# A change to a kernel

A Trainium2 kernel in raw Bass. Each change is traced through the code before it is run; then its result is given, and at the end why.

## The inputs

From the reference program:

~~~python
kernel_name = 'mk_xattn_ffn_d2_seqx_r8_0dfbd4'
~~~

The reference program's inputs, by name, type and shape:

~~~text
x: float32 [4, 256, 256]
ctx_2048: float32 [4, 256, 256]
L0_ffn_router_w: float32 [32, 256]
L0_ffn_router_b: float32 [32]
L0_ffn_gate_w: float32 [32, 192, 256]
L0_ffn_up_w: float32 [32, 192, 256]
L0_ffn_down_w: float32 [32, 256, 192]
L0_ffn_shared_gate_w: float32 [192, 256]
L0_ffn_shared_up_w: float32 [192, 256]
L0_ffn_shared_down_w: float32 [256, 192]
L1_xattn_gamma: float32 []
L1_ffn_gate_w: float32 [8, 256]
L1_ffn_w1: float32 [8, 176, 256]
L1_ffn_w2: float32 [8, 176, 256]
L1_ffn_w3: float32 [8, 256, 176]
L1_ffn_sw1: float32 [352, 256]
L1_ffn_sw2: float32 [352, 256]
L1_ffn_sw3: float32 [256, 352]
~~~

## The kernel

This version passes the check below. Parts that the changes do not touch are left out, as marked.

~~~python
from contextlib import ExitStack
import numpy as np
import concourse.bass as bass
from concourse import mybir
ALU = mybir.AluOpType
ACT = mybir.ActivationFunctionType
AX = mybir.AxisListType
F32 = mybir.dt.float32
F16 = mybir.dt.float16
BF16 = mybir.dt.bfloat16
I32 = mybir.dt.int32
U32 = mybir.dt.uint32
P = 128
LN_EPS = 1e-5
FP8_MAX = 448.0
ACT_EPS = 1e-4
W_EPS = 1e-6
ROUTED_SCALE = 1.8
BUFS = 4
EARLY = 9
HEAD = 32
class Moe:
    def __init__(self, name, E, K, half, shared, n_tok, unroll):
        self.name, self.E, self.K, self.J, self.S = name, E, K, half, shared
        most = (n_tok * K + (P - 1) * E) // P
        self.unroll = unroll
        self.tiles = -(-most // unroll) * unroll
        self.gu = 2 * 2 * 2 * half
def mk_xattn_ffn(nc, x, ctx, ctxT, router_w0, router_b0, w_gu0, w_dn0, gamma, router_w1, w_gu1, w_dn1, out):
    NT, _, H = x.shape
    C = H // P
    n_tok = NT * P
    NB = ctx.shape[0]
    HPT = P // HEAD
    nheads = NT * HPT
    SCALE = float(HEAD) ** -0.5
    L0 = Moe("m0", router_w0.shape[2], 4, w_dn0.shape[0], 1, n_tok, 16)
    L1 = Moe("m1", router_w1.shape[2], 2, w_dn1.shape[0], 2, n_tok, 8)
    for L in (L0, L1):
        L.stride = L.gu + 2 * H
    with ExitStack() as es:
        def sb(name, shape, dt=F32):
            return es.enter_context(nc.sbuf_tensor(name, shape, dt))
        def sem(name):
            return es.enter_context(nc.semaphore(name))
        bank = [es.enter_context(nc.psum_tensor(f"bank{i}", [P, 512], F32)) for i in range(8)]
        W_COLS = (L0.S + L0.E) * L0.stride
# ... lines 48 to 86 left out
        def routed(name, shape_of, dt=F32, rows=P):
            flat = sb(name, [rows, max(int(np.prod(shape_of(L))) for L in (L0, L1))], dt)
            for L in (L0, L1):
                shape = shape_of(L)
                v = flat[:, 0:int(np.prod(shape))]
                small[L.name][name] = v.rearrange("p (t k) -> p t k", t=shape[0]) if len(shape) == 2 else v
        routed("lg", lambda L: (NT, L.E))
        routed("m16", lambda L: (NT, L.E), BF16)
# ... lines 95 to 102 left out
        for n in ("cnt", "ntc", "endc"):
            routed(n, lambda L: (1,))
        routed("ntr", lambda L: (P,), BF16)
        routed("cmp", lambda L: (L.tiles,), BF16)
        routed("startb", lambda L: (L.E,))
        routed("tab", lambda L: (L.tiles,), U32)
        routed("te", lambda L: (L.tiles,), rows=1)
        routed("etab", lambda L: (L.tiles,), I32, rows=1)
        nm = sb("att_nm", [P, 4, 2])
        def part(at, cols):
            return arena[:, at:at + cols], at + cols
        LATE = 4
        late0 = (W_COLS // L0.stride - LATE) * L0.stride
        at = late0
        v_c, at = part(at, NB * C * H)
        c_c, at = part(at, NB * C * H)
        wq, at = part(at, NB * C * H // 2)
        assert at <= W_COLS
        wq = wq.bitcast(BF16).rearrange("p (b k n) -> p b k n", b=NB, k=C)
        v_x = xn[:].rearrange("p t h -> p (t h)")
        qx = ysb[:].rearrange("p s h -> p (s h)").bitcast(BF16)
        xqT = xg[:].rearrange("p s h -> p (s h)").bitcast(BF16).rearrange("p (t k m) -> p t k m", t=NT, k=C)
        L1_SCRATCH_AT, BACK_AT = 24000, 30000
        RS = {}
        for L, at in ((L0, late0), (L1, L1_SCRATCH_AT)):
            d = {}
            n = NT * L.K * L.E
            d["oh"], at0 = part(at, n)
            d["pr"], at0 = part(at0, n)
            d["base"], at0 = part(at0, NT * L.E)
            d["pos1"], at = part(at, NT * L.K * P // 2)
            d["til1"], at = part(at, NT * L.K * L.tiles // 2)
            at = max(at, at0)
            last = -(-(W_COLS - at) // L0.stride)
            d["xT"], at = part(at, NT * H)
            d["last"] = last
            d["xT"] = d["xT"].rearrange("p (t c m) -> p t c m", t=NT, c=C)
            d["oh"] = d["oh"].rearrange("p (t k e) -> p t k e", t=NT, k=L.K)
            d["pr"] = d["pr"].rearrange("p (t k e) -> p t k e", t=NT, k=L.K)
            d["base"] = d["base"].rearrange("p (t e) -> p t e", t=NT)
            d["pos1"] = d["pos1"].bitcast(F16).rearrange("p (a m) -> p a m", m=P)
            d["til1"] = d["til1"].bitcast(F16).rearrange("p (a m) -> p a m", m=L.tiles)
            assert at <= W_COLS
            RS[L.name] = d
        at = 0
        _, at = part(at, (L1.S + L1.E) * L1.stride)
        vT, at = part(at, NB * C * H)
        vT = vT.rearrange("p (b k n) -> p b k n", b=NB, k=C)
        k_sb, at = part(at, NT * H)
        k_sb = k_sb.rearrange("p (t n) -> p t n", t=NT)
        pr_sb, at = part(at, 4 * 2 * H)
        pT_sb, at = part(at, 2 * HPT * 2 * H)
        pr_sb = pr_sb.rearrange("p (b q k) -> p b q k", b=4, q=2)
        pT_sb = pT_sb.rearrange("p (b k q) -> p b k q", b=2 * HPT, k=2)
        inv_sb, at = part(at, H)
        att_sb, at = part(at, H)
        assert at <= L1_SCRATCH_AT
        c_x, at1 = part((L0.S + 2 * EARLY) * L0.stride, NT * H)
        assert at1 <= (L0.S + 3 * EARLY) * L0.stride
        back_rows = {}
        at = BACK_AT
        for L in (L0, L1):
            r, _ = part(at, NT * L.K * H)
            back_rows[L.name] = r.rearrange("p (t k h) -> p t k h", t=NT, k=L.K)
            assert at + NT * L.K * H <= W_COLS
        xn_d = {L.name: nc.dram_tensor(L.name + "_xn", (n_tok, H), F32, kind="Internal").ap() for L in (L0, L1)}
        ys_d = {L.name: nc.dram_tensor(L.name + "_ys", (L.tiles * P, H), F32, kind="Internal").ap() for L in (L0, L1)}
        batch_in = [sem(f"batch_in{b}") for b in range(NB)]
        ctxT_in = sem("ctxT_in")
        kv_in = [sem(f"kv_in{b}") for b in range(NB)]
        q_ready = sem("q_ready")
        small_in = sem("small_in")
        w_shared, w_early, w_late, w1_in = sem("w_shared"), sem("w_early"), sem("w_late"), sem("w1_in")
        consts = sem("consts")
        dve_step = sem("dve_step")
        pool_step = sem("pool_step")
        amc_ready, amcT_done, diag_ready, amb_done = (sem(n) for n in ("amc_ready", "amcT_done", "diag_ready", "amb_done"))
        c_mag, wq_ready, xq_ready, xqT_done, xqT_sb, xp_done, x1_ready = (
            sem(n) for n in ("c_mag", "wq_ready", "xq_ready", "xqT_done", "xqT_sb", "xp_done", "x1_ready"))
        rows_back = [sem(f"rows_back{t}") for t in range(NT)]
        rows_in = {L0.name: 16 * L0.K, L1.name: 16 * (L0.K + L1.K)}
        M = {}
        for L in (L0, L1):
            m = {n: sem(f"{L.name}_{n}") for n in (
                "xn_ready xn_stored rt_T rt_Tsb logits exp_in exp_out mask counts ntiles starts "
                "cmp owner table_e onehots tokens table idx_col idx_seen t_done xT_copied g_done "
                "sg_ready h_ready ht_done hT_copied d_done y_copied ").split()}
            m["xg_in"] = [sem(f"{L.name}_xg_in{i}") for i in range(BUFS)]
            m["y_stored"] = [sem(f"{L.name}_y_stored{i}") for i in range(BUFS)]
            m["early"] = {n: sem(f"{L.name}_early_{n}") for n in
                          "g_done evacuated h_ready ht_done hT_copied d_done y_copied added".split()}
            m["after"] = {n: sem(f"{L.name}_after_{n}") for n in
                          "g_done evacuated h_ready ht_done hT_copied d_done added".split()}
            M[L.name] = m
        x2_ready, s_done, nm_ready, p_raw, p_ready, tp_done, pT_ready, av_done, x3_ready = (
            sem(n) for n in ("x2_ready", "s_done", "nm_ready", "p_raw", "p_ready", "tp_done", "pT_ready", "av_done", "x3_ready"))
        inv_ready, att_ready = sem("inv_ready"), sem("att_ready")
        stats_ready, rstd_ready = sem("stats_ready"), sem("rstd_ready")
        out_ready, stored = sem("out_ready"), sem("stored")
        block = es.enter_context(nc.Block())
        def turns(eng, L, turn):
            n = L.tiles // L.unroll
            turn(0, 0, True, False)
            with eng.Fori(1, n - 1) as g:
                turn(g * L.unroll, g, False, False)
            turn((n - 1) * L.unroll, n - 1, False, True)
        every = {L.name: [(i, t) for i in range(L.S) for t in range(NT)] for L in (L0, L1)}
        n_early = {"m0": 5, "m1": 2}
        n_mid = {"m0": 3, "m1": 3}
        early_work = {n: every[n][:n_early[n]] for n in every}
        after_work = {n: every[n][n_early[n]:] for n in every}
        def inverse_deviation(engine, link, tiles, scale):
            a, b = tiles[0], tiles[-1] + 1
            h, r, w = ve[:, a:b], rstd[:, a:b], nt[:, a:b]
            link(engine.tensor_scalar(h, mv[:, a:b, 1], LN_EPS, -0.5 / scale ** 2, ALU.add, ALU.mult))
            link(engine.tensor_scalar(r.bitcast(I32), h.bitcast(I32), -0.5, float(0x5F3759DF - 2 ** 30 - 2 ** 22),
                                      ALU.mult, ALU.add))
            for _ in range(3):
                link(engine.tensor_tensor(w, h, r, ALU.mult))
                link(engine.tensor_tensor(w, w, r, ALU.mult))
                if engine is nc.vector:
                    link(engine.scalar_tensor_tensor(out=r, in0=w, scalar=1.5, in1=r, op0=ALU.add, op1=ALU.mult))
                else:
                    link(engine.tensor_scalar(w, w, 1.5, None, ALU.add))
                    link(engine.tensor_tensor(r, w, r, ALU.mult))
        by_pool = {5: ((4, 5), SCALE), 12: ((0, 1), 1.0), 14: ((6, 7), SCALE), 20: ((2, 3), 1.0), 28: ((4, 5), 1.0)}
        @block.sync
        def _(sp):
            for t in range(0, NT, 2):
                sp.dma_start(x_sb[:, t:t + 2, :], x[t:t + 2].rearrange("t p h -> p t h")).then_inc(batch_in[t // 2], 16)
            n0 = L0.S + L0.E
            def experts(L, a, b, w_gu, w_dn, done):
                w = arena[:, a * L.stride:b * L.stride].rearrange("p (e c) -> p e c", c=L.stride)
                sp.dma_start(w[:, :, 0:L.gu], w_gu[:, a:b, :]).then_inc(done, 16)
                sp.dma_start(w[0:L.J, :, L.gu:L.stride], w_dn[:, a:b, :]).then_inc(done, 16)
            def store_xn(L):
                m = M[L.name]
                sp.wait_ge(m["xn_ready"], NT)
                sp.dma_start(xn_d[L.name].rearrange("(t p) h -> p t h", p=P), xn[:]).then_inc(m["xn_stored"], 16)
            def store_tiles(L):
                m = M[L.name]
                def turn(base, group, first, last):
                    for j in range(L.unroll):
                        sp.wait_ge(m["y_copied"], base + j + 1)
                        b = j % BUFS
                        sp.dma_start(ys_d[L.name][bass.ds((base + j) * P, P), :], ysb[:, b, :]).then_inc(m["y_stored"][b], 16)
                turns(sp, L, turn)
                for b in range(BUFS):
                    sp.wait_ge(m["y_stored"][b], 16 * (L.tiles // BUFS))
            sp.wait_ge(ctxT_in, 16)
            experts(L0, 0, L0.S, w_gu0, w_dn0, w_shared)
            for i, a in enumerate(range(L0.S, n0 - LATE, EARLY)):
                if i == 2:
                    sp.wait_ge(xq_ready, 2)
                experts(L0, a, min(a + EARLY, n0 - LATE), w_gu0, w_dn0, w_early)
            store_xn(L0)
            last = RS["m0"]["last"]
            sp.wait_ge(M["m0"]["table"], 1)
            experts(L0, n0 - LATE, n0 - last, w_gu0, w_dn0, w_late)
            sp.wait_ge(M["m0"]["early"]["g_done"], n_early["m0"])
            sp.wait_ge(M["m0"]["after"]["g_done"], n_mid["m0"])
            experts(L0, n0 - last, n0, w_gu0, w_dn0, w_late)
            store_tiles(L0)
            sp.wait_ge(M["m0"]["d_done"], L0.tiles)
            for b in range(NB):
                sp.dma_start(k_sb[:, 2 * b:2 * b + 2, :], ctx[b].rearrange("(k p) n -> p k n", p=P)).then_inc(kv_in[b], 16)
                sp.dma_start(vT[:, b], ctxT[b].rearrange("(k p) n -> p k n", p=P)).then_inc(kv_in[b], 16)
            for t in range(NT):
                sp.wait_ge(rows_back[t], rows_in["m0"])
            cuts = [(L1.S + L1.E) * i // 3 for i in range(4)]
            for i in range(3):
                experts(L1, cuts[i], cuts[i + 1], w_gu1, w_dn1, w1_in)
            store_xn(L1)
            store_tiles(L1)
            for t in range(NT):
                sp.wait_ge(out_ready, t + 1)
                sp.dma_start(out[t], x_sb[:, t, :]).then_inc(stored, 16)
            sp.wait_ge(stored, 16 * NT)
        @block.gpsimd
        def _(pool):
            step = [0]
            def link(ins):
                step[0] += 1
                ins.then_inc(pool_step, 1)
                pool.wait_ge(pool_step, step[0])
            link(nc.gpsimd.memset(ident[:], 0.0))
            link(nc.gpsimd.memset(ident16[:], 0.0))
            link(nc.gpsimd.memset(ones16[:], 1.0))
            link(nc.gpsimd.memset(ones32[:], 1.0))
            for i in (ident, ident16):
                nc.gpsimd.affine_select(out=i[:], in_=i[:], compare_op=ALU.not_equal, fill=1.0, base=0,
                                        pattern=[[-1, P]], channel_multiplier=1).then_inc(consts, 1)
            nc.gpsimd.affine_select(out=tri16[:], in_=ones16[:], compare_op=ALU.is_gt, fill=0.0, base=0,
                                    pattern=[[1, P]], channel_multiplier=-1).then_inc(consts, 1)
            nc.gpsimd.affine_select(out=tri_in16[:], in_=ones16[:], compare_op=ALU.is_ge, fill=0.0, base=0,
                                    pattern=[[1, P]], channel_multiplier=-1).then_inc(consts, 1)
            for buf, pattern, rows in ((iota16, [[1, P]], 0), (iota_e, [[1, L0.E]], 0), (thr, [[P, NT]], 0),
                                       (tokid, [[P, NT]], 1)):
                nc.gpsimd.iota(buf[:], pattern, base=0, channel_multiplier=rows,
                               allow_small_or_imprecise_dtypes=True).then_inc(consts, 1)
            pool.wait_ge(c_mag, 1)
            link(nc.gpsimd.tensor_tensor(v_c, v_c, c_c, ALU.add))
            nc.gpsimd.tensor_tensor(wq.rearrange("p b k n -> p (b k n)"), v_c, c_c, ALU.subtract).then_inc(wq_ready, 1)
            def early_shared(L):
                q, work = M[L.name]["early"], early_work[L.name]
                for n in range(len(work) + 1):
                    if n < len(work):
                        pool.wait_ge(q["evacuated"], n + 1)
                        if n >= 2:
                            pool.wait_ge(q["ht_done"], n - 1)
                        nc.gpsimd.tensor_tensor(hh[:, n % 2, 0:2 * L.J], sg[:, n % 2, 0:2 * L.J], up[:, n % 2, 0:2 * L.J],
                                                ALU.mult).then_inc(q["h_ready"], 1)
                    if n >= 1:
                        t = work[n - 1][1]
                        pool.wait_ge(q["y_copied"], n)
                        nc.gpsimd.tensor_tensor(x_sb[:, t, :], x_sb[:, t, :], ysb[:, (n - 1) % 2, :],
                                                ALU.add).then_inc(q["added"], 1)
            def gathers(L):
                m, d = M[L.name], small[L.name]
                pool.wait_ge(m["xn_stored"], 16)
                pool.wait_ge(m["table"], 1)
                def turn(base, group, first, last):
                    for j in range(L.unroll):
                        s, b = base + j, j % BUFS
                        if not first or j >= BUFS:
                            pool.wait_ge(m["t_done"], s - BUFS + 1)
                        nc.gpsimd.tensor_copy(gidx[:, b:b + 1], d["tab"][:, bass.ds(s, 1)]).then_inc(m["idx_col"], 1)
                        pool.wait_ge(m["idx_col"], s + 1)
                        pool.sem_inc(m["idx_seen"], 1)
                        nc.gpsimd.indirect_dma_start(
                            out=xg[:, b, :], out_offset=None, in_=xn_d[L.name],
                            in_offset=bass.IndirectOffsetOnAxis(ap=gidx[:, b:b + 1], axis=0)).then_inc(m["xg_in"][b], 16)
                turns(pool, L, turn)
            def gather_back(L):
                m, d = M[L.name], small[L.name]
                for b in range(BUFS):
                    pool.wait_ge(m["y_stored"][b], 16 * (L.tiles // BUFS))
                for t in range(NT):
                    for k in range(L.K):
                        nc.gpsimd.indirect_dma_start(
                            out=back_rows[L.name][:, t, k, :], out_offset=None, in_=ys_d[L.name],
                            in_offset=bass.IndirectOffsetOnAxis(ap=d["back"][:, t, k:k + 1], axis=0)
                        ).then_inc(rows_back[t], 16)
            early_shared(L0)
            gathers(L0)
            gather_back(L0)
            for i, g in enumerate(sorted(by_pool)):
                pool.wait_ge(stats_ready, i + 1)
                inverse_deviation(nc.gpsimd, link, *by_pool[g])
                pool.sem_inc(rstd_ready, 1)
            early_shared(L1)
            gathers(L1)
            gather_back(L1)
        @block.scalar
        def _(act):
            act.dma_start(v_c.rearrange("p (b k n) -> p b k n", b=NB, k=C),
                          ctxT.rearrange("b (k p) n -> p b k n", p=P)).then_inc(ctxT_in, 16)
            act.dma_start(rw0[:], router_w0).then_inc(small_in, 16)
            act.dma_start(rb0[:], router_b0.to_broadcast([P, L0.E])).then_inc(small_in, 16)
            act.dma_start(rw1[:], router_w1).then_inc(small_in, 16)
            act.dma_start(gamma_sb[:], gamma.to_broadcast([P, 1])).then_inc(small_in, 16)
            for i in range(2):
                act.wait_ge(xqT_done, i + 1)
                nc.scalar.activation(xqT[:, 4 * i:4 * i + 4].rearrange("p t k m -> p (t k m)"),
                                     bank[i][:].bitcast(BF16), ACT.Copy).then_inc(xqT_sb, 1)
            def router_copies(L, pairs):
                m = M[L.name]
                for i in pairs:
                    act.wait_ge(m["rt_T"], i + 1)
                    nc.scalar.activation(RS[L.name]["xT"][:, 2 * i:2 * i + 2].rearrange("p t c m -> p (t c m)"),
                                         bank[i % 2][:], ACT.Copy).then_inc(m["rt_Tsb"], 1)
            def hT_out(L, q, n):
                act.wait_ge(q["ht_done"], n + 1)
                if n >= 2:
                    act.wait_ge(q["d_done"], n - 1)
                nc.scalar.activation(hT[0:L.J, n % 2].rearrange("p a m -> p (a m)"), bank[6][0:L.J, 0:2 * P],
                                     ACT.Copy).then_inc(q["hT_copied"], 1)
            def early_shared(L):
                q, J2, N = M[L.name]["early"], 2 * L.J, len(early_work[L.name])
                for n in range(N + 1):
                    if n >= 1:
                        hT_out(L, q, n - 1)
                    if n < N:
                        act.wait_ge(q["g_done"], n + 1)
                        if n >= 2:
                            act.wait_ge(q["h_ready"], n - 1)
                        nc.scalar.activation(sg[:, n % 2, 0:J2], bank[4 + n % 2][:, 0:J2], ACT.Silu)
                        nc.scalar.activation(up[:, n % 2, 0:J2], bank[4 + n % 2][:, J2:2 * J2],
                                             ACT.Copy).then_inc(q["evacuated"], 1)
                    if n >= 1:
                        act.wait_ge(q["d_done"], n)
                        if n >= 3:
                            act.wait_ge(q["added"], n - 2)
                        nc.scalar.activation(ysb[:, (n - 1) % 2, :], bank[7][:, 0:H], ACT.Copy).then_inc(q["y_copied"], 1)
            def after_shared(L, a, b):
                q, J2 = M[L.name]["after"], 2 * L.J
                for n in range(a, b + 1):
                    if n > a:
                        hT_out(L, q, n - 1)
                    if n < b:
                        act.wait_ge(q["g_done"], n + 1)
                        if n >= 2:
                            act.wait_ge(q["h_ready"], n - 1)
                        nc.scalar.activation(sg[:, n % 2, 0:J2], bank[4 + n % 2][:, 0:J2],
                                             ACT.Silu).then_inc(q["evacuated"], 1)
            def tiles(L):
                m = M[L.name]
                def xT_copy(s, j, early):
                    act.wait_ge(m["t_done"], s + 1)
                    if not early:
                        act.wait_ge(m["g_done"], s - 1)
                    nc.scalar.activation(xT[:, j % 2].rearrange("p c m -> p (c m)"), bank[j % 2][:, 0:H],
                                         ACT.Copy).then_inc(m["xT_copied"], 1)
                def turn(base, group, first, last):
                    if first:
                        xT_copy(0, 0, True)
                    for j in range(L.unroll):
                        s = base + j
                        if not (last and j == L.unroll - 1):
                            xT_copy(s + 1, j + 1, first and j + 1 < 2)
                        act.wait_ge(m["g_done"], s + 1)
                        if not first or j >= 2:
                            act.wait_ge(m["h_ready"], s - 1)
                        nc.scalar.activation(sg[:, j % 2, 0:2 * L.J], bank[2 + j % 2][:, 0:2 * L.J],
                                             ACT.Silu).then_inc(m["sg_ready"], 1)
                turns(act, L, turn)
            router_copies(L0, range(NT // 2))
            early_shared(L0)
            after_shared(L0, 0, n_mid["m0"])
            tiles(L0)
            act.wait_ge(M["m0"]["exp_in"], 1)
            nc.scalar.activation(small["m0"]["rw"][:], small["m0"]["rw"][:], ACT.Exp).then_inc(M["m0"]["exp_out"], 1)
            def softmax_exp(g):
                act.wait_ge(nm_ready, g + 1)
                if g >= 4:
                    act.wait_ge(tp_done, g - 3)
                for q in range(2):
                    nc.scalar.activation(pr_sb[:, g % 4, q, :], bank[g % 4][:, q * H:(q + 1) * H], ACT.Exp,
                                         bias=nm[:, g % 4, q:q + 1]).then_inc(p_raw, 1)
            def pT_copy(g):
                act.wait_ge(tp_done, g + 1)
                if g >= 2 * HPT:
                    act.wait_ge(av_done, g // HPT - 1)
                nc.scalar.activation(pT_sb[:, g % (2 * HPT)].rearrange("p k q -> p (k q)"), bank[4 + g % 2][:],
                                     ACT.Copy).then_inc(pT_ready, 1)
# ... lines 448 to 463 left out
        def _(dve):
            step = [0]
            def link(ins):
                step[0] += 1
                ins.then_inc(dve_step, 1)
                dve.wait_ge(dve_step, step[0])
            V = nc.vector
            def statistics(tiles, arrived=None):
                for t in tiles:
                    if arrived is not None and t % 2 == 0:
                        dve.wait_ge(arrived[t // 2], 16)
                    ins = V.bn_stats(st[:, t, :], x_sb[:, t, :])
                link(ins)
                for t in tiles:
                    ins = V.bn_aggr(mv[:, t, :], st[:, t, :])
                return ins
            def normalise(tiles, done=None):
                for t in tiles:
                    ins = V.tensor_scalar(xn[:, t, :], x_sb[:, t, :], mv[:, t, 0:1], rstd[:, t:t + 1],
                                          ALU.subtract, ALU.mult)
                    if done is not None:
                        ins.then_inc(done, 1)
                return ins
            def layernorm(tiles, done=None):
                link(statistics(tiles))
                inverse_deviation(V, link, tiles, 1.0)
                return normalise(tiles, done)
            def power_of_two(c, v):
                link(V.tensor_scalar(c.bitcast(I32), v.bitcast(I32), 0x7F800000, None, ALU.bitwise_and))
                return V.tensor_scalar(c, c, 2.0 ** -6, 1.5 * 2.0 ** 20, ALU.max, ALU.mult)
            link(statistics(range(NT // 2), batch_in))
            dve.wait_ge(ctxT_in, 16)
# ... lines 496 to 539 left out
            def routing(L):
                m, d, r = M[L.name], small[L.name], RS[L.name]
                E, K = L.E, L.K
                dve.wait_ge(m["logits"], NT)
                lg = bank[2][:, 0:NT * E].rearrange("p (t e) -> p t e", t=NT)
                if L is L0:
                    dve.wait_ge(small_in, 64)
                    link(V.tensor_tensor(d["lg"][:], lg, rb0[:].unsqueeze(1).broadcast_to([P, NT, E]), ALU.add))
                else:
                    link(V.tensor_copy(d["lg"][:], lg))
                if L is L1:
                    link(V.tensor_reduce(d["s1"][:], d["lg"][:], AX.X, ALU.max))
                    V.tensor_tensor(d["lg"][:], d["lg"][:], d["s1"][:].unsqueeze(2).broadcast_to([P, NT, E]),
# ... lines 553 to 567 left out
                with nc.allow_low_precision(reason="sums of at most one 1"):
                    V.tensor_reduce(d["m16"][:], r["oh"].rearrange("p t k e -> p t e k"), AX.X,
                                    ALU.add).then_inc(m["mask"], 1)
                if L is L0:
                    V.tensor_tensor(d["rw"][:], d["top"][:, :, 0:K], d["top"][:, :, 0:1].broadcast_to([P, NT, K]),
                                    ALU.subtract).then_inc(m["exp_in"], 1)
                else:
                    V.tensor_copy(d["rw"][:], d["top"][:, :, 0:K])
                dve.wait_ge(m["counts"], 1)
# ... lines 577 to 579 left out
                V.tensor_scalar(d["ntr"][0:E, :], ones16[0:E, :], d["ntc"][0:E, :], None, ALU.mult).then_inc(m["ntiles"], 1)
                dve.wait_ge(m["starts"], 1)
                link(V.tensor_copy(d["endc"][0:E, :], bank[3][0:E, 8:9]))
                V.tensor_scalar(d["cmp"][0:E, :], iota16[0:E, 0:L.tiles], d["endc"][0:E, :], None,
                                ALU.is_ge).then_inc(m["cmp"], 1)
                link(V.tensor_scalar(d["startb"][:], bank[3][:, 16:16 + E], float(P), None, ALU.mult))
                link(V.tensor_tensor(r["base"], bank[2][:, 0:NT * E].rearrange("p (t e) -> p t e", t=NT),
                                     d["startb"][:].unsqueeze(1).broadcast_to([P, NT, E]), ALU.add))
                link(V.tensor_tensor(r["pr"], r["oh"], r["base"].unsqueeze(2).broadcast_to([P, NT, K, E]), ALU.mult))
                link(V.tensor_reduce(d["slotf"][:], r["pr"], AX.X, ALU.add))
                V.tensor_copy(d["back"][:], d["slotf"][:])
                link(V.tensor_copy(d["sloti"][:], d["slotf"][:]))
                V.tensor_scalar(d["ti"][:], d["sloti"][:], 7, None, ALU.logical_shift_right)
                link(V.tensor_scalar(d["pi"][:], d["sloti"][:], P - 1, None, ALU.bitwise_and))
                V.tensor_copy(d["tf"][:], d["ti"][:])
                link(V.tensor_copy(d["pf"][:], d["pi"][:]))
                link(V.tensor_tensor(r["til1"], iota16[:, 0:L.tiles].unsqueeze(1).broadcast_to([P, NT * K, L.tiles]),
                                     d["tf"][:].rearrange("p t k -> p (t k)").unsqueeze(2).broadcast_to([P, NT * K, L.tiles]),
                                     ALU.is_equal))
                for t in range(NT):
                    w = r["til1"][:, t * K:(t + 1) * K, :]
                    V.tensor_scalar(w, w, tokid[:, t:t + 1], None, ALU.mult)
                    for k in range(K):
                        V.tensor_scalar(r["pos1"][:, t * K + k, :], iota16[:], d["pf"][:, t, k:k + 1], None,
                                        ALU.is_equal).then_inc(m["onehots"], 1)
                dve.wait_ge(m["owner"], 1)
                link(V.tensor_scalar(d["te"][:], bank[1][0:1, 0:L.tiles], float(E - 1), None, ALU.min))
                V.tensor_scalar(d["etab"][:], d["te"][:], float(L.S), float(L.stride), ALU.add,
                                ALU.mult).then_inc(m["table_e"], 1)
                dve.wait_ge(m["tokens"], 1)
                V.tensor_copy(d["tab"][:], bank[0][:, 0:L.tiles]).then_inc(m["table"], 1)
            def after_shared(L, a, b, last=False):
                q, J2, work = M[L.name]["after"], 2 * L.J, after_work[L.name]
                for n in range(a, b + 1):
                    if n < b:
                        dve.wait_ge(q["evacuated"], n + 1)
                        if n >= 2:
                            dve.wait_ge(q["ht_done"], n - 1)
                        V.tensor_tensor(hh[:, n % 2, 0:J2], sg[:, n % 2, 0:J2], bank[4 + n % 2][:, J2:2 * J2],
                                        ALU.mult).then_inc(q["h_ready"], 1)
                    if n > a:
                        t = work[n - 1][1]
                        dve.wait_ge(q["d_done"], n)
                        V.tensor_tensor(x_sb[:, t, :], x_sb[:, t, :], bank[7][:, 0:H], ALU.add).then_inc(q["added"], 1)
                        if last and work[n - 1][0] == L.S - 1:
                            dve.wait_ge(q["added"], n)
                            combine(L, t, out_ready)
            def tiles(L):
                m = M[L.name]
                J2 = 2 * L.J
                def ht_copy(s, j, early):
                    dve.wait_ge(m["ht_done"], s + 1)
                    if not early:
                        dve.wait_ge(m["d_done"], s - 1)
                    V.tensor_copy(hT[0:L.J, j % 2].rearrange("p a m -> p (a m)"),
                                  bank[4 + j % 2][0:L.J, 0:2 * P]).then_inc(m["hT_copied"], 1)
                def y_copy(s, j, first, group):
                    dve.wait_ge(m["d_done"], s + 1)
                    if not first or j >= BUFS:
                        dve.wait_ge(m["y_stored"][j % BUFS], 16 * (group * (L.unroll // BUFS) + j // BUFS))
                    V.tensor_copy(ysb[:, j % BUFS, :], bank[6 + j % 2][:, 0:H]).then_inc(m["y_copied"], 1)
                def turn(base, group, first, last):
                    for j in range(L.unroll):
                        s = base + j
                        if not (first and j == 0):
                            ht_copy(s - 1, j - 1, first and j - 1 < 2)
                        dve.wait_ge(m["sg_ready"], s + 1)
                        if not first or j >= 2:
                            dve.wait_ge(m["ht_done"], s - 1)
                        V.tensor_tensor(hh[:, j % 2, 0:J2], sg[:, j % 2, 0:J2], bank[2 + j % 2][:, J2:2 * J2],
                                        ALU.mult).then_inc(m["h_ready"], 1)
                        if not (first and j == 0):
                            y_copy(s - 1, j - 1, first, group)
                    if last:
                        ht_copy(base + L.unroll - 1, L.unroll - 1, False)
                        y_copy(base + L.unroll - 1, L.unroll - 1, False, group)
                turns(dve, L, turn)
            def combine(L, t, ready):
                m, d, rows = M[L.name], small[L.name], back_rows[L.name]
                dve.wait_ge(rows_back[t], rows_in[L.name])
                for k in range(L.K):
                    ins = V.scalar_tensor_tensor(out=x_sb[:, t, :], in0=rows[:, t, k, :], scalar=d["rw"][:, t, k:k + 1],
                                                 in1=x_sb[:, t, :], op0=ALU.mult, op1=ALU.add)
                    if k < L.K - 1:
                        link(ins)
                ins.then_inc(ready, 1)
            layernorm(range(NT), M["m0"]["xn_ready"])
            routing(L0)
            after_shared(L0, 0, n_mid["m0"])
            tiles(L0)
            d = small["m0"]
            dve.wait_ge(M["m0"]["exp_out"], 1)
            link(V.tensor_reduce(d["s2"][:], d["rw"][:], AX.X, ALU.add))
            link(V.reciprocal(d["s2"][:], d["s2"][:]))
            link(V.tensor_scalar(d["s2"][:], d["s2"][:], ROUTED_SCALE, None, ALU.mult))
            link(V.tensor_tensor(d["rw"][:], d["rw"][:], d["s2"][:].unsqueeze(2).broadcast_to([P, NT, L0.K]), ALU.mult))
            def head_max(g):
                dve.wait_ge(s_done, g + 1)
                if g >= 4:
                    dve.wait_ge(p_raw, 2 * g - 6)
                V.tensor_reduce(nm[:, g % 4, :], bank[g % 4][:].rearrange("p (q k) -> p q k", q=2),
                                AX.X, ALU.max, negate=True).then_inc(nm_ready, 1)
            def tile_out(t):
                dve.wait_ge(av_done, t + 1)
                V.reciprocal(inv_sb, bank[7][:, 0:H]).then_inc(inv_ready, 1)
                dve.wait_ge(inv_ready, t + 1)
                V.scalar_tensor_tensor(out=att_sb, in0=bank[6][:, 0:H], scalar=gamma_sb[:], in1=inv_sb,
                                       op0=ALU.mult, op1=ALU.mult).then_inc(att_ready, 1)
                dve.wait_ge(att_ready, t + 1)
                V.tensor_tensor(x_sb[:, t, :], x_sb[:, t, :], att_sb, ALU.add).then_inc(x3_ready, 1)
            def take(t):
                combine(L0, t, x2_ready)
                dve.wait_ge(x2_ready, t + 1)
            dve.wait_ge(small_in, 64)
            dve.wait_ge(M["m0"]["early"]["added"], n_early["m0"])
            dve.wait_ge(M["m0"]["after"]["added"], n_mid["m0"])
            def queries(tiles, deviations=False):
                if not deviations:
                    link(statistics(tiles))
                    inverse_deviation(V, link, tiles, SCALE)
                normalise(tiles, q_ready)
            take(0)
            queries([0])
            take(1)
            queries([1])
            take(2)
            take(3)
            between = {0: [lambda: queries([2, 3])]}
            for t in range(4, NT, 2):
                at = HPT * t - 11
                between.setdefault(at - 2, []).append(lambda t=t: take(t))
                between.setdefault(at, []).append(lambda t=t: take(t + 1))
            for g in range(4):
                head_max(g)
                for work in between.get(g, []):
                    work()
            for g in range(nheads):
                if g >= 4:
                    for work in between.get(g, []):
                        work()
                if g in by_pool:
                    statistics(by_pool[g][0]).then_inc(stats_ready, 1)
                if g - 3 in by_pool:
                    group_tiles, scale = by_pool[g - 3]
                    dve.wait_ge(rstd_ready, sum(k <= g - 3 for k in by_pool))
                    if scale == SCALE:
                        queries(group_tiles, True)
                    else:
                        normalise(group_tiles, M["m1"]["xn_ready"])
                if g + 4 < nheads:
                    head_max(g + 4)
                if g % HPT == 2 and g > HPT:
                    t = g // HPT - 1
                    tile_out(t)
                    dve.wait_ge(x3_ready, t + 1)
            tile_out(NT - 1)
            dve.wait_ge(x3_ready, NT)
            layernorm([NT - 2, NT - 1], M["m1"]["xn_ready"])
            routing(L1)
            after_shared(L1, 0, n_mid["m1"])
            tiles(L1)
# ... lines 741 to 743 left out
        def _(pe):
            T = nc.tensor
# ... lines 746 to 765 left out
            def shared_steps(L, part, a, b, start, end):
                q = M[L.name][part]
                work = (early_work if part == "early" else after_work)[L.name]
                J2 = 2 * L.J
                for n in range(start, end):
# ... lines 771 to 788 left out
                    if n > a:
                        pe.wait_ge(q["hT_copied"], n)
                        if n >= 2:
                            pe.wait_ge(q["y_copied" if part == "early" else "added"], n - 1)
                        elif part == "after":
                            pe.wait_ge(M[L.name]["early"]["y_copied"], n_early[L.name])
# ... lines 795 to 799 left out
            def turn_rows(L, i):
                m = M[L.name]
                pe.wait_ge(m["xn_ready"], 2 * i + 2)
                if i >= 2:
                    pe.wait_ge(m["rt_Tsb"], i - 1)
                for t in (2 * i, 2 * i + 1):
                    for c in range(C):
                        at = ((t % 2) * C + c) * P
                        ins = T.transpose(bank[i % 2][:, at:at + P], xn[:, t, c * P:(c + 1) * P], ident[:])
                ins.then_inc(m["rt_T"], 1)
            def routing(L, rw, w_in, turned=0):
                m, d, r = M[L.name], small[L.name], RS[L.name]
                E, K = L.E, L.K
# ... lines 813 to 823 left out
                N = n_early[L.name]
# ... lines 825 to 849 left out
                shared_steps(L, "after", 0, n_mid[L.name], 0, n_mid[L.name] + 1)
            def tiles(L):
# ... lines 852 to 855 left out
                def weights_of(s):
                    return pe.value_load(d["etab"][0:1, bass.ds(s, 1)], min_val=0, max_val=top)
                def turn_in(s, j, group, early):
                    pe.wait_ge(m["xg_in"][j % BUFS], 16 * (group * (L.unroll // BUFS) + j // BUFS + 1))
                    if not early:
                        pe.wait_ge(m["xT_copied"], s - 1)
                    for c in range(C):
                        ins = T.transpose(bank[j % 2][:, c * P:(c + 1) * P], xg[:, j % BUFS, c * P:(c + 1) * P], ident[:])
                    ins.then_inc(m["t_done"], 1)
                def gate_up(j, c, off):
                    return T.matmul(bank[2 + j % 2][:, 0:2 * J2], xT[:, j % 2, c, :],
                                    arena[:, bass.ds(off + c * 2 * J2, 2 * J2)], start=(c == 0), stop=(c == C - 1))
                def turn_h(s, j, early):
                    pe.wait_ge(m["h_ready"], s + 1)
                    if not early:
                        pe.wait_ge(m["hT_copied"], s - 1)
                    for a in range(2):
                        ins = T.transpose(bank[4 + j % 2][0:L.J, a * P:(a + 1) * P], hh[:, j % 2, a * L.J:(a + 1) * L.J],
                                          ident[:])
                    ins.then_inc(m["ht_done"], 1)
                def down(s, j, off, early):
                    pe.wait_ge(m["hT_copied"], s + 1)
                    if not early:
                        pe.wait_ge(m["y_copied"], s - 1)
                    for a in range(2):
                        ins = T.matmul(bank[6 + j % 2][:, 0:H], hT[0:L.J, j % 2, a, :],
                                       arena[0:L.J, bass.ds(off + L.gu + a * H, H)], start=(a == 0), stop=(a == 1))
                    ins.then_inc(m["d_done"], 1)
                def turn(base, group, first, last):
                    before = None if first else weights_of(base - 1)
                    off = weights_of(base)
                    for j in range(L.unroll):
# ... lines 888 to 892 left out
                        gate_up(j, 0, off)
                        if before is not None:
                            turn_h(s - 1, j - 1, first and j - 1 < 2)
                        if not (last and j == L.unroll - 1):
                            turn_in(s + 1, j + 1, group, first and j + 1 < 2)
                        gate_up(j, 1, off).then_inc(m["g_done"], 1)
                        after = weights_of(s + 1) if j + 1 < L.unroll else None
                        if before is not None:
                            down(s - 1, j - 1, before, first and j - 1 < 2)
                        before, off = off, after
                    if last:
                        turn_h(base + L.unroll - 1, L.unroll - 1, False)
                        down(base + L.unroll - 1, L.unroll - 1, before, False)
                turn_in(0, 0, 0, True)
                turns(pe, L, turn)
# ... lines 908 to 925 left out
            def turn_p(g):
                pe.wait_ge(p_raw, 2 * g + 2)
                if g >= 2:
                    pe.wait_ge(pT_ready, g - 1)
                for k in range(2):
                    for q in range(2):
                        ins = T.transpose(bank[4 + g % 2][:, (2 * k + q) * P:(2 * k + q + 1) * P],
                                          pr_sb[:, g % 4, q, k * P:(k + 1) * P], ident[:])
                ins.then_inc(tp_done, 1)
# ... lines 935 to 965 left out
            shared_steps(L1, "after", n_mid["m1"], len(after_work["m1"]), n_mid["m1"], len(after_work["m1"]) + 1)
def kernel(**inputs):
# ... lines 968 to 971 left out
    def chunks(w):
        n, h = w.shape
        return np.ascontiguousarray(w.T.reshape(h // P, P, n).transpose(1, 0, 2))
    def experts(gate, up, down):
        e, i, h = gate.shape
        gu = np.concatenate([gate, up], axis=1).transpose(2, 0, 1).reshape(h // P, P, e, 2 * i).transpose(1, 2, 0, 3)
        dn = down.transpose(2, 0, 1).reshape(2, i // 2, e, h).transpose(1, 2, 0, 3)
        return np.ascontiguousarray(gu.reshape(P, e, -1)), np.ascontiguousarray(dn.reshape(i // 2, e, -1))
    def halves(w, i, axis):
        return np.stack(np.split(w, w.shape[axis] // i, axis=axis))
    i0 = a["L0_ffn_gate_w"].shape[1]
    gu0, dn0 = experts(*(np.concatenate([halves(a["L0_ffn_shared_" + n], i0, ax), a["L0_ffn_" + n]])
# ... lines 984 to 988 left out
    H = x.shape[2]
# ... lines 990 to 997 left out
    args = [nc.dram_tensor(n, v.shape, mybir.dt.from_np(v.dtype), kind="ExternalInput").ap() for n, v in arrays.items()]
    out = nc.dram_tensor("out", arrays["x"].shape, F32, kind="ExternalOutput").ap()
    mk_xattn_ffn(nc, *args, out)
    r = run_bass_kernel_spmd(nc, [arrays], core_ids=[0])
    return r.results[0]["out"].reshape(x.shape)
~~~

## The check

Each version is built for the chip and then run in the instruction-level simulator with its race detector on. The run must end, and the outputs must be finite and agree with the reference within bounds. A version can fail by a data race, a semaphore race, a deadlock, NaN or inf, wrong values, a read of memory that it has not written, or a refusal by the build. The simulator fills memory that was never written with NaN and refuses most reads of bytes that still belong to an earlier tile. The race detector takes semaphore waits and drains, with what follows from them, as order. Queue order serves between TensorE's matmuls and transposes, except in the row-tile case below; on another engine it does not order a compute instruction's write after an earlier compute instruction's read, whatever the distance. It also counts as data races, when nothing orders them, two engines on one PSUM bank and 32-partition quadrant, reads included; two matmuls from different row tiles of one tiling mode into one bank and quadrant; and two Pool instructions in which different Q7 cores both read or both write the same 16 partitions, the cores being counted from each operand's start partition. A wait on an engine's compute instruction covers its earlier compute instructions. Most reads of SBUF or PSUM bytes last written under another tensor's name are refused, padding included.

## Change 1, to the kernel above

~~~diff
--- before.py
+++ after.py
@@ -179,8 +179,9 @@
         amc_ready, amcT_done, diag_ready, amb_done = (sem(n) for n in ("amc_ready", "amcT_done", "diag_ready", "amb_done"))
         c_mag, wq_ready, xq_ready, xqT_done, xqT_sb, xp_done, x1_ready = (
             sem(n) for n in ("c_mag", "wq_ready", "xq_ready", "xqT_done", "xqT_sb", "xp_done", "x1_ready"))
-        rows_back = [sem(f"rows_back{t}") for t in range(NT)]
-        rows_in = {L0.name: 16 * L0.K, L1.name: 16 * (L0.K + L1.K)}
+        rows_back = [sem("rows_back_even"), sem("rows_back_odd")]
+        def returned(L, t, k):
+            return 16 * ((0 if L is L0 else NT * L0.K // 2) + (t * L.K + k) // 2 + 1)
         M = {}
         for L in (L0, L1):
             m = {n: sem(f"{L.name}_{n}") for n in (
@@ -267,8 +268,8 @@
             for b in range(NB):
                 sp.dma_start(k_sb[:, 2 * b:2 * b + 2, :], ctx[b].rearrange("(k p) n -> p k n", p=P)).then_inc(kv_in[b], 16)
                 sp.dma_start(vT[:, b], ctxT[b].rearrange("(k p) n -> p k n", p=P)).then_inc(kv_in[b], 16)
-            for t in range(NT):
-                sp.wait_ge(rows_back[t], rows_in["m0"])
+            for k in range(2):
+                sp.wait_ge(rows_back[k], returned(L0, NT - 1, L0.K - 2 + k))
             cuts = [(L1.S + L1.E) * i // 3 for i in range(4)]
             for i in range(3):
                 experts(L1, cuts[i], cuts[i + 1], w_gu1, w_dn1, w1_in)
@@ -339,10 +340,12 @@
                     pool.wait_ge(m["y_stored"][b], 16 * (L.tiles // BUFS))
                 for t in range(NT):
                     for k in range(L.K):
+                        if t or k >= 2:
+                            pool.wait_ge(rows_back[k % 2], returned(L, t, k) - 16)
                         nc.gpsimd.indirect_dma_start(
                             out=back_rows[L.name][:, t, k, :], out_offset=None, in_=ys_d[L.name],
                             in_offset=bass.IndirectOffsetOnAxis(ap=d["back"][:, t, k:k + 1], axis=0)
-                        ).then_inc(rows_back[t], 16)
+                        ).then_inc(rows_back[k % 2], 16)
             early_shared(L0)
             gathers(L0)
             gather_back(L0)
@@ -656,8 +659,8 @@
                 turns(dve, L, turn)
             def combine(L, t, ready):
                 m, d, rows = M[L.name], small[L.name], back_rows[L.name]
-                dve.wait_ge(rows_back[t], rows_in[L.name])
                 for k in range(L.K):
+                    dve.wait_ge(rows_back[k % 2], returned(L, t, k))
                     ins = V.scalar_tensor_tensor(out=x_sb[:, t, :], in0=rows[:, t, k, :], scalar=d["rw"][:, t, k:k + 1],
                                                  in1=x_sb[:, t, :], op0=ALU.mult, op1=ALU.add)
                     if k < L.K - 1:
~~~

### Trace

1. The hunks, in order.
 - Semaphores: `rows_back` shrinks from NT semaphores to two, "rows_back_even" and "rows_back_odd". `rows_in` goes, and `returned(L, t, k)` replaces it as a count function.
 - Sync block: NT waits on `rows_in["m0"]` become two waits, one per semaphore, placed before the L1 weight loads.
 - Pool `gather_back`: a wait is added before each indirect DMA except t=0, k<2, and the increment moves from `rows_back[t]` to `rows_back[k % 2]`. The buffers are `back_rows`, `ys_d` and `d["back"]`, all unchanged.
 - DVE `combine`: one wait per tile becomes one wait per k, inside the loop.

2. Sizes. `by_pool` names tiles up to 7, and with its last pair plus `layernorm([NT - 2, NT - 1])` this gives NT = 8. `Moe("m0", ..., 4, ...)` gives L0.K = 4, and L1.K = 2. Both are even, so the parity of `t * L.K + k` is the parity of k. Each semaphore therefore receives exactly half of each layer's DMAs: 16 per semaphore for L0, then 8 for L1.

3. Does `returned` equal the ordinal of the DMA on its semaphore?
 - L0, t=0: k=0 gives 16*(0//2+1)=16 on even, k=1 gives 16*(1//2+1)=16 on odd, k=2 gives 32 on even, k=3 gives 32 on odd.
 - L0, t=3: k=0 gives 16*(12//2+1)=112. Before it, tiles 0 to 2 put two each on even, so it is the seventh, and 7*16=112.
 - L0, t=7: k=2 gives 16*(30//2+1)=256, and k=3 gives 16*(31//2+1)=256.
 - L1: the base is NT*L0.K//2 = 16. At t=0, k=0 and k=1 give 16*17=272. At t=7, k=1 gives 16*(16+15//2+1)=384.
 Every count is the DMA's own ordinal times 16, continuing from 256 into 272 with no hole.

4. Can a wait be met by a mixture of two DMAs' partial increments? The Trainium skill warns that two DMAs in flight on one semaphore can make a wait for 16*(k+1) pass before DMA k has landed, because each DMA posts sixteen separate +1s. Here the added line is `pool.wait_ge(rows_back[k % 2], returned(L, t, k) - 16)`.
 For L0, t=0, k=2 Pool waits for even >= 16, which is all of DMA k=0, before issuing. For t=1, k=0 the wait is 48-16=32, all of t=0, k=2. For t=7, k=3 it is 256-16=240. At most one DMA is therefore in flight per semaphore, and a value of 16n is reached only by the nth. The even and odd streams have separate semaphores and cannot fill each other's counts.

5. The exempt issues are t=0, k=0 and k=1, in both layers. For L0 the semaphores are at zero with nothing earlier on them. For L1, is the previous DMA on the same semaphore (the sixteenth, reaching 256) known to be complete when L1's first is issued?
 Sync executes `sp.wait_ge(rows_back[k], returned(L0, NT - 1, L0.K - 2 + k))`, where k=0 gives t=7, k=2 → 256 and k=1 gives t=7, k=3 → 256. Only after that does sync run `experts(L1, ...)`, `store_xn(L1)` and `store_tiles(L1)`. Pool's L1 `gather_back` starts with waits on L1's `y_stored`, which are incremented by DMAs that sync issues after those two waits. Completion at 256 on both semaphores therefore precedes the L1 increments through a semaphore chain.

6. Is any earlier waiter still at its wait when L1 raises the count? DVE's last L0 waits are in `take(7)`, at 256 on both semaphores. They precede `x3_ready`, the closing layernorm and its `xn_ready` increments in DVE's stream, and `take` itself closes with `dve.wait_ge(x2_ready, t + 1)`. Sync's `store_xn(L1)` needs all NT of `xn_ready`, and Pool's L1 `gathers` waits on `xn_stored`. Every L0 wait is past before the value can leave 256.

7. Does DVE read each row only after it lands? For tile t the new loop waits `rows_back[k % 2] >= returned(L, t, k)` and then reads `rows[:, t, k, :]`.
 - t=0: waits 16 even, 16 odd, 32 even, 32 odd, each directly ahead of its own read.
 - t=4: k=1 waits for odd >= 16*(17//2+1)=144, the ninth odd DMA, which is t=4, k=1.
 - L1, t=7: k=0 waits for even >= 384, the last even DMA.
 Each wait names the DMA that wrote the bytes read, so reading k=0 earlier than before exposes no unlanded row. No later DMA writes the same slot within the layer.

8. The in-place accumulation in `combine`: each step reads and writes `x_sb[:, t, :]`. For k < K-1, `link(ins)` waits on `dve_step`, and the next rows wait comes after that. The last instruction increments `ready`. Moving the wait removes no ordering between the additions. Could the first addition now start ahead of Pool's early shared addition to the same tile? For L0, DVE waits for `early.added` and `after.added` before `take(0)`. For L1, Pool's `early_shared(L1)` waits on DVE-to-ACT chains and finishes issuing before `gathers(L1)`. Its last `added` is not waited on by DVE in the printed lines, but Pool's data reaches DVE through the gathers: a tile's `idx_col` wait on Pool covers earlier Pool instructions, and `xg_in`, `t_done`, `d_done` lead on to DVE's tiles, all before `combine`. The first wait in `combine` is on a Pool DMA issued later still.

9. Reuse of the `back_rows` arena: L0 and L1 both begin at `BACK_AT`, so L1's DMA at t=0 overwrites L0 rows. The reads of those rows are ordered by the chain in step 6, and the earlier DMA writes by step 5. The L1 expert loads behind sync's waits still see all 32 L0 row DMAs finished: 256 on each semaphore is 16+16 DMAs, the same set that the eight waits of 64 covered.

10. Could Pool's new blocking make a cycle? Each new wait depends only on a DMA that Pool has already issued, and DMA engines wait on nothing. After L0's gather-back Pool goes on to `stats_ready`, which DVE raises each time after the takes of the tiles concerned, and those takes wait on Pool only for the row DMAs. The last two DMAs need no Pool wait. In L1, `combine` is the consumer and Pool does not wait on it. No loop appears.

11. Names: `returned` is a closure over `NT` and `L0`, defined before the blocks that use it. All printed uses of `rows_in` are replaced. Left-out lines cannot be inspected for further uses, and nothing printed points to one. Six fewer semaphores are allocated. No operand shape changes.

12. Weighing: the riskiest new access is DVE's read of `rows[:, t, k, :]` behind a semaphore shared by many DMAs. It is closed by Pool's `returned(L, t, k) - 16` wait, and at the layer boundary by sync's two waits for 256. No fault was met, so the forecast is that the version passes.

Verdict before the run: it passes the check (chance of passing: 95 in 100).

### Result

The version passed the check. It also gave the right result on a Trainium2 chip.

## Why change 1 passed

A near version failed with a semaphore race:

~~~text
SemaphoreRace: Pool (I-921) waits for semaphore $129 rows_back0 >= 16, which can be met by Pool (I-915) (incremented it to 16) and also by Pool (I-918) (incremented it to 32): on hardware the wait may pass after either.
~~~

From that version to this one:

~~~diff
--- before.py
+++ after.py
@@ -180,6 +180,7 @@
         c_mag, wq_ready, xq_ready, xqT_done, xqT_sb, xp_done, x1_ready = (
             sem(n) for n in ("c_mag", "wq_ready", "xq_ready", "xqT_done", "xqT_sb", "xp_done", "x1_ready"))
-        rows_back = [sem(f"rows_back{t}") for t in range(NT)]
-        rows_in = {L0.name: 16 * L0.K, L1.name: 16 * (L0.K + L1.K)}
+        rows_back = [sem("rows_back_even"), sem("rows_back_odd")]
+        def returned(L, t, k):
+            return 16 * ((0 if L is L0 else NT * L0.K // 2) + (t * L.K + k) // 2 + 1)
         M = {}
         for L in (L0, L1):
@@ -268,6 +269,6 @@
                 sp.dma_start(k_sb[:, 2 * b:2 * b + 2, :], ctx[b].rearrange("(k p) n -> p k n", p=P)).then_inc(kv_in[b], 16)
                 sp.dma_start(vT[:, b], ctxT[b].rearrange("(k p) n -> p k n", p=P)).then_inc(kv_in[b], 16)
-            for t in range(NT):
-                sp.wait_ge(rows_back[t], rows_in["m0"])
+            for k in range(2):
+                sp.wait_ge(rows_back[k], returned(L0, NT - 1, L0.K - 2 + k))
             cuts = [(L1.S + L1.E) * i // 3 for i in range(4)]
             for i in range(3):
@@ -338,14 +339,12 @@
                 for b in range(BUFS):
                     pool.wait_ge(m["y_stored"][b], 16 * (L.tiles // BUFS))
-                before = rows_in[L.name] - 16 * L.K
                 for t in range(NT):
                     for k in range(L.K):
-                        if t * L.K + k >= 2:
-                            t2, k2 = divmod(t * L.K + k - 2, L.K)
-                            pool.wait_ge(rows_back[t2], before + 16 * (k2 + 1))
+                        if t or k >= 2:
+                            pool.wait_ge(rows_back[k % 2], returned(L, t, k) - 16)
                         nc.gpsimd.indirect_dma_start(
                             out=back_rows[L.name][:, t, k, :], out_offset=None, in_=ys_d[L.name],
                             in_offset=bass.IndirectOffsetOnAxis(ap=d["back"][:, t, k:k + 1], axis=0)
-                        ).then_inc(rows_back[t], 16)
+                        ).then_inc(rows_back[k % 2], 16)
             early_shared(L0)
             gathers(L0)
@@ -661,6 +660,6 @@
             def combine(L, t, ready):
                 m, d, rows = M[L.name], small[L.name], back_rows[L.name]
-                dve.wait_ge(rows_back[t], rows_in[L.name])
                 for k in range(L.K):
+                    dve.wait_ge(rows_back[k % 2], returned(L, t, k))
                     ins = V.scalar_tensor_tensor(out=x_sb[:, t, :], in0=rows[:, t, k, :], scalar=d["rw"][:, t, k:k + 1],
                                                  in1=x_sb[:, t, :], op0=ALU.mult, op1=ALU.add)
~~~

The easiest place to break was sharing one counting semaphore among many row DMAs. A wait for 16n names the nth DMA only if no later DMA on that semaphore can add to the count first; the Trainium skill states that a DMA posts its 16 as separate increments, so two in flight can mix.

The line that holds it is `pool.wait_ge(rows_back[k % 2], returned(L, t, k) - 16)`. Before each issue but a layer's first two it waits for the previous DMA on the same semaphore, so one at most is in flight, and DVE's per-k wait in `combine` names the DMA whose row it reads. At the layer boundary the sync waits for 256 on both semaphores do the same.

The near version kept `rows_back[t]` and waited two DMAs back: for t=0, k=2 it waited `rows_back[0] >= 16` while k=0 and k=1 were both in flight on `rows_back0`. The message says just that: the wait for 16 can be met by I-915 or by I-918, likely k=0 and k=1. Here k=0 and k=1 increment different semaphores, so 16 on the even one can come only from k=0.

The trace in hindsight. The forecast was right. Step 4 decided it, with steps 3 and 5 supplying the counts and the layer boundary: even 16 before t=0, k=2; 32 before t=1, k=0; 240 before t=7, k=3; 256 before L1. These recount correctly.

Step 6's "They precede `x3_ready`" is false for two of its increments: `tile_out(0)` at g=6 and `tile_out(1)` at g=10 come before `take(7)` at g=13. Its chain rests on the closing layernorm and stands.

Step 10's "The last two DMAs need no Pool wait" is true only of their completion, which Pool does not wait for; read of their issue it is false: the added guard `if t or k >= 2` makes t=7, k=2 and k=3 wait for 240 on their semaphores. The exempt pair is the first two, t=0, k=0 and k=1. Its finding of no cycle still stands, since each wait needs only DMAs already issued.

The pass settles the doubt about unseen uses of `rows_in` in step 11. Step 8's L1 chain runs through partly left-out code.

To carry over. When several DMAs share a counting semaphore, check for each wait that every DMA on that same semaphore which it does not count is ordered after that wait or after the increments it counts (here the issuer waits for the previous DMA before issuing the next), and that each reader's count is at least the ordinal of the DMA it needs; waiting two DMAs back works only if the two in flight increment different semaphores.
